# A change to a kernel

A Trainium2 kernel in Tile for eight cores. Each change is traced through the code before it is run; then its result is given, and at the end why.

## The inputs

From the reference program:

~~~python
kernel_name = 'mk_seq_preln_d1_jaxref_r8_2bed22'
~~~

The reference program's inputs, by name, type and shape, before any split over the cores:

~~~text
L0_attn_x: bfloat16 [2, 2048, 128]
L0_attn_in_proj_w: bfloat16 [128, 512]
L0_attn_conv_w: bfloat16 [256, 4]
L0_attn_conv_b: bfloat16 [256]
L0_attn_x_proj_w: bfloat16 [256, 40]
L0_attn_dt_proj_w: bfloat16 [8, 256]
L0_attn_dt_proj_b: bfloat16 [256]
L0_attn_A_log: bfloat16 [256, 16]
L0_attn_D: bfloat16 [256]
L0_attn_out_proj_w: bfloat16 [256, 128]
L0_attn_ln_g: bfloat16 [128]
L0_attn_ln_b: bfloat16 [128]
L0_ffn_centroids: bfloat16 [8, 128]
L0_ffn_gamma: bfloat16 [8, 128]
L0_ffn_beta: bfloat16 [8, 128]
L0_ffn_W1: bfloat16 [8, 512, 128]
L0_ffn_b1: bfloat16 [8, 512]
L0_ffn_W2: bfloat16 [8, 128, 512]
L0_ffn_b2: bfloat16 [8, 128]
~~~

## The kernel

This version passes the check below.

~~~python
from concourse import mybir
import concourse.bass as bass
F32 = mybir.dt.float32
BF = mybir.dt.bfloat16
U32 = mybir.dt.uint32
AF = mybir.ActivationFunctionType
OP = mybir.AluOpType
RG = [list(range(8))]
NCH = 4
TC = 512
TL = 64
PAD = 32
EPS = 1e-5
NEG = -1e30
DLY = 2
LOOK = 4
def input_shard_spec():
    return {
        "L0_attn_dt_proj_w": (None, "core_b"),
        "L0_attn_dt_proj_b": ("core_b",),
        "L0_attn_A_log": ("core_b", "hbm"),
        "L0_attn_D": ("core_b",),
    }
def kernel(tc, ins, outs):
    nc = tc.nc
    V, S, G, PE, SY = nc.vector, nc.scalar, nc.gpsimd, nc.tensor, nc.sync
    I = {k[3:]: v[tuple(slice(None) for _ in v.shape)] for k, v in ins.items()}
    out = outs[0][:, :, :]
    from contextlib import ExitStack
    with ExitStack() as st:
        P = st.enter_context(tc.sbuf_pool(name="const", bufs=1))
        W = st.enter_context(tc.sbuf_pool(name="work", bufs=2))
        DR = st.enter_context(tc.tile_pool(name="dr", bufs=1, space=bass.MemoryType.DRAM))
        PJ = st.enter_context(tc.psum_pool(name="pj", bufs=3))
        YP = st.enter_context(tc.psum_pool(name="yp", bufs=1))
        TR = st.enter_context(tc.psum_pool(name="tr", bufs=1))
        HP = st.enter_context(tc.psum_pool(name="hp", bufs=2))
        MO = st.enter_context(tc.psum_pool(name="mo", bufs=1))
        xb = P.tile([128, PAD + NCH * TC], BF, name="xb")
        wt = P.tile([128, 8, 1024], BF, name="wt")
        ys = P.tile([128, NCH, 8, TL], BF, name="ys")
        yr = P.tile([128, NCH, 8, TL], BF, name="yr")
        fs_ = P.tile([128, NCH, 128], BF, name="fs_")
        fin = P.tile([128, NCH, 8, 128], BF, name="fin")
        st.enter_context(tc.manual_schedule())
        cc = st.enter_context(tc.collective(replica_groups=RG, shared_outs=[xb[:, PAD:], wt[:], yr[:], fin[:]], sems=3 * NCH + 1))
        SX, SW, SYR, SF = cc.sems[0:NCH], cc.sems[NCH], cc.sems[NCH + 1:2 * NCH + 1], cc.sems[2 * NCH + 1:3 * NCH + 1]
        one = P.tile([128, 1], F32, name="one")
        G.memset(one[:], 1.0)
        idf = P.tile([128, 128], F32, name="idf")
        G.memset(idf[:], 1.0)
        G.affine_select(out=idf[:], in_=idf[:], compare_op=OP.is_equal, fill=0.0, base=0,
                        pattern=[[-1, 128]], channel_multiplier=1)
        nh = P.tile([128, 8], F32, name="nh")
        G.memset(nh[:], -0.5)
        iou = P.tile([128, 8], U32, name="iou")
        G.iota(iou[:], pattern=[[1, 8]], base=0, channel_multiplier=0)
        mb = P.tile([128, 8, 512], BF, name="mb")
        ohT = [P.tile([128, 128], BF, name=f"ohT{k}") for k in range(2)]
        nid = P.tile([8, 8], F32, name="nid")
        pidg = G.partition_id()
        gb = (pidg >> 1) & 1
        go = 1 - gb
        G.tensor_scalar(nid[:], idf[0:8, 0:8], 1.0, -NEG, OP.subtract, OP.mult)
        for t in ohT:
            G.memset(t[:], 0.0)
        G.memset(mb[:, 0:4, :], 0.0)
        x0 = P.tile([128, 2, 4, 128], BF, name="x0")
        xv0 = I["attn_x"].rearrange("b (c p k) d -> b c p k d", c=NCH, k=4)
        SY.dma_start(out=x0[:, 0], in_=xv0[0, 0])
        SY.dma_start(out=x0[:, 1], in_=xv0[1, 0])
        rowa = P.tile([6, 128], BF, name="rowa")
        rows = P.tile([24, 128], BF, name="rows")
        alog = P.tile([128, 8], BF, name="alog")
        cwb = P.tile([128, 2, 512], BF, name="cwb")
        dtw = P.tile([8, 128], BF, name="dtw")
        ip = P.tile([128, 2, 2, 128], BF, name="ip")
        wx = P.tile([128, 2, 40], BF, name="wx")
        S.dma_start(out=rowa[0:1, :], in_=I["attn_ln_g"].unsqueeze(0))
        S.dma_start(out=cwb[:].rearrange("p b f -> p (b f)"),
                    in_=I["attn_conv_w"].rearrange("d k -> (d k)").unsqueeze(0).broadcast_to((128, 1024)))
        S.dma_start(out=rowa[1:2, :], in_=I["attn_ln_b"].unsqueeze(0))
        S.dma_start(out=rowa[2:4, :], in_=I["attn_conv_b"].rearrange("(b d) -> b d", b=2))
        S.activation(one[:], one[:], AF.Sqrt)
        S.dma_start(out=rowa[4:5, :], in_=I["attn_dt_proj_b"].unsqueeze(0))
        S.dma_start(out=rowa[5:6, :], in_=I["attn_D"].unsqueeze(0))
        S.dma_start(out=dtw[:], in_=I["attn_dt_proj_w"][:, :])
        SY.dma_start(out=wx[:], in_=I["attn_x_proj_w"].rearrange("(b d) c -> d b c", b=2))
        SY.dma_start(out=ip[:].rearrange("p z b d -> p (z b d)"), in_=I["attn_in_proj_w"][:, :])
        pid = SY.partition_id()
        xt = P.tile([128, NCH, 128], BF, name="xt")
        xv = I["attn_x"].rearrange("b (c r t) d -> b r t c d", c=NCH, r=8)
        SY.dma_start(out=xt[0:64, :, :], in_=xv[0, bass.ds(pid, 1)].squeeze(0))
        SY.dma_start(out=xt[64:128, :, :], in_=xv[1, bass.ds(pid, 1)].squeeze(0))
        SY.dma_start(out=alog[:], in_=I["attn_A_log"][:, :])
        w1r = P.tile([128, 4, 128], BF, name="w1r")
        SY.dma_start(out=w1r[:], in_=I["ffn_W1"][bass.ds(pid, 1)].squeeze(0).rearrange("(k f) d -> f k d", k=4))
        w2r = P.tile([128, 512], BF, name="w2r")
        SY.dma_start(out=w2r[:], in_=I["ffn_W2"][bass.ds(pid, 1)].squeeze(0))
        b1t = P.tile([8, 512], BF, name="b1t")
        SY.dma_start(out=b1t[:], in_=I["ffn_b1"][:, :])
        SY.dma_start(out=rows[0:8, :], in_=I["ffn_gamma"][:, :])
        SY.dma_start(out=rows[8:16, :], in_=I["ffn_beta"][:, :])
        SY.dma_start(out=rows[16:24, :], in_=I["ffn_centroids"][:, :])
        wo = P.tile([128, 2, 128], BF, name="wo")
        SY.dma_start(out=wo[:], in_=I["attn_out_proj_w"].rearrange("(b d) m -> d b m", b=2))
        b2 = P.tile([128, 128], BF, name="b2")
        wrm = P.tile([128, 512], BF, name="wrm")
        V.memset(wrm[:], 0.0)
        V.memset(b2[:], 0.0)
        SY.dma_start(out=b2[0:8, :], in_=I["ffn_b2"][:, :])
        idb = P.tile([128, 128], BF, name="idb")
        sel = P.tile([16, 8, 128], BF, name="sel")
        avg = P.tile([128, 128], F32, name="avg")
        V.memset(xb[:, 0:PAD], 0.0)
        V.memset(avg[:], 1.0 / 128)
        V.tensor_copy(idb[:], idf[:])
        pidv = V.partition_id()
        va = (pidv >> 2) & 1
        vb = (pidv >> 1) & 1
        vo = 1 - vb
        vh = pidv & 1
        V.tensor_copy(sel[:], idb[0:16, 0:8].unsqueeze(2).broadcast_to((16, 8, 128)))
        def warm(k):
            for _ in range(k):
                w = PJ.tile([128, 512], F32, name="wps", tag="pj")
                PE.matmul(w[:], wrm[:, 0:128], wrm[:], start=True, stop=True)
        def lnstat(src, name):
            st6 = P.tile([128, 4, 6], F32, name="st" + name)
            mv = P.tile([128, 4, 2], F32, name="mv" + name)
            for c in range(4):
                V.bn_stats(st6[:, c, :], src[:, c, :])
            for c in range(4):
                V.bn_aggr(mv[:, c, :], st6[:, c, :])
            rs = P.tile([128, 2, 4], F32, name="rs" + name)
            V.tensor_scalar(rs[:, 0, :], mv[:, :, 1], 1.0 + EPS, EPS * EPS, OP.mult, OP.add)
            V.tensor_scalar(rs[:, 1, :], mv[:, :, 1], EPS, None, OP.add)
            return mv, rs
        warm(16)
        pa = P.tile([128, 6], F32, name="pa")
        pps0 = TR.tile([128, 6], BF, name="pps0", tag="tr")
        PE.transpose(pps0[:], rowa[:], idb[0:6, 0:6])
        xh = P.tile([128, 4, 128], F32, name="xh")
        x0o = x0[:, bass.ds(va, 1)].squeeze(1)
        mv0, rs0 = lnstat(x0o, "a")
        rq0 = P.tile([128, 2, 4], F32, name="rq0")
        S.activation(rq0[:], rs0[:], AF.Sqrt)
        am = P.tile([128, 8], F32, name="am")
        S.activation(am[:], alog[:], AF.Exp)
        S.activation(one[:], one[:], AF.Silu)
        wk = P.tile([128, 2, 4, 128], BF, name="wk")
        for j, v in ((0, gb), (1, go)):
            G.tensor_tensor(wk[:, j, :, :], ip[:, 0, bass.ds(v, 1), :].broadcast_to((128, 4, 128)),
                            cwb[:, bass.ds(v, 1), :].squeeze(1).rearrange("p (d k) -> p k d", k=4), OP.mult)
        wxx = P.tile([128, 2, 24], BF, name="wxx")
        for s, v in ((0, vb), (1, vo)):
            V.tensor_copy(wxx[:, s, 0:8], wx[:, bass.ds(v, 1), 0:8].squeeze(1))
            V.tensor_copy(wxx[:, s, 8:24].rearrange("p (s n) -> p s n", s=2),
                          wx[:, bass.ds(v, 1), 8:40].squeeze(1).rearrange("p (s h n) -> p s h n", s=2, h=2)[:, :, bass.ds(vh, 1), :].squeeze(2))
        wdT = P.tile([8, 2, 128], BF, name="wdT")
        wdp = HP.tile([8, 2, 128], BF, name="wdp", tag="hp")
        for s in range(2):
            PE.transpose(wdp[:, s, :], wxx[:, s, 0:8], idb[:])
        rr0 = P.tile([128, 2, 4], F32, name="rr0")
        V.reciprocal(rr0[:], rq0[:])
        tph = [PJ.tile([128, 2, 128], F32, name="tp", tag="pj") for _ in range(2)]
        for k in range(4):
            V.tensor_scalar(xh[:, k, :], x0o[:, k, :], mv0[:, k, 0:1], rr0[:, 0, k:k + 1], OP.subtract, OP.mult)
            PE.transpose(tph[k // 2][:, k % 2, :], xh[:, k, :], idf[:])
        V.tensor_copy(pa[:], pps0[:])
        LNG, LNB, DTB, DD = pa[:, 0:1], pa[:, 1:2], pa[:, 4:5], pa[:, 5:6]
        V.tensor_copy(wdT[:], wdp[:])
        xb0 = xb[:, PAD:PAD + TC].rearrange("p (t k) -> p k t", k=4)
        V.tensor_scalar(xb0[:, 0:2, :], tph[0][:], LNG, LNB, OP.mult, OP.add)
        S.activation(xb0[:, 2:4, :], tph[1][:], AF.Identity, scale=LNG, bias=LNB)
        CB = P.tile([128, 2], F32, name="cb")
        V.tensor_copy(CB[:, 0:1], pa[:, 2:4][:, bass.ds(vb, 1)])
        V.tensor_copy(CB[:, 1:2], pa[:, 2:4][:, bass.ds(vo, 1)])
        wdq = HP.tile([128, 2, 128], F32, name="wdq", tag="hp")
        for s in range(2):
            PE.matmul(wdq[:, s, :], wdT[:, s, :], dtw[:], start=True, stop=True)
        wd = P.tile([128, 2, 2, 128], BF, name="wd")
        V.tensor_copy(wd[:, 0], wdq[:])
        V.tensor_tensor(wd[:, 1], wdq[:], wd[:, 0], OP.subtract)
        mv, rsb = lnstat(xt, "b")
        rr = P.tile([128, 2, 4], F32, name="rr")
        G.tensor_tensor(rr[:].rearrange("p a c -> p (a c)"), rsb[:].rearrange("p a c -> p (a c)"), nh[:], OP.pow)
        G.memset(mb[:, 4:8, :], 0.0)
        def mbrow(*es):
            for e in es:
                G.tensor_scalar(mb[0:8, e, :], b1t[:], idf[0:8, e:e + 1], nid[:, e:e + 1], OP.mult, OP.add)
        mbrow(0, 1, 2)
        V.tensor_scalar(am[:], am[:], -1.0, None, OP.mult)
        wz = P.tile([128, 128], BF, name="wz")
        V.tensor_copy(wz[:], ip[:, 1, bass.ds(vb, 1), :].squeeze(1))
        xs = P.tile([128, NCH, 2, 4, TL], BF, name="xs")
        tpx = MO.tile([128, 3, 128], F32, name="tpx", tag="mop")
        def xn_prep():
            for c in range(1, NCH):
                V.tensor_scalar(xh[:, c, :], xt[:, c, :], mv[:, c, 0:1], rr[:, 0, c:c + 1], OP.subtract, OP.mult)
                PE.transpose(tpx[:, c - 1, :], xh[:, c, :], idf[:])
        def xn_send(c):
            src = tpx[:, c - 1, :].rearrange("p (a t) -> p a t", a=2).unsqueeze(2).broadcast_to((128, 2, 4, TL))
            V.tensor_scalar(xs[:, c], src, LNG, LNB, OP.mult, OP.add)
            dst = xb[:, PAD + c * TC:PAD + (c + 1) * TC].rearrange("p (r t) -> p r t", r=8)
            inc = cc.remote_dma_broadcast_einops(dst, xs[:, c].rearrange("p a x t -> p (a x) t"), remote_sem=SX[c],
                                                 rearrange="R p S f -> S p R f")
            cc.wait_inc(SX[c], inc, acquire=[xb[:, PAD + c * TC:PAD + (c + 1) * TC]])
        ddg = P.tile([128, 128], BF, name="ddg")
        dh = P.tile([128, 1], F32, name="dh")
        cen = P.tile([128, 8], F32, name="cen")
        pc = P.tile([128, 24], F32, name="pc")
        GAM, BET, CEN = pc[:, 0:8], pc[:, 8:16], pc[:, 16:24]
        def late_params():
            V.tensor_scalar(dh[:], DD, 0.5, None, OP.mult)
            V.tensor_scalar(ddg[:], idb[:], dh[:], None, OP.mult)
            pps = TR.tile([128, 24], BF, name="pps", tag="tr")
            PE.transpose(pps[:], rows[:], idb[0:24, 0:24])
            V.tensor_copy(pc[:], pps[:])
            cm = TR.tile([128, 8], F32, name="cm", tag="tr")
            PE.matmul(cm[:], avg[:], CEN, start=True, stop=True)
            V.tensor_tensor(cen[:], CEN, cm[:], OP.subtract)
        uo = P.tile([128, NCH, TC], BF, name="uo")
        ux = P.tile([128, NCH, TC], BF, name="ux")
        zs = P.tile([128, NCH, TC], F32, name="zs")
        dbc = P.tile([16, NCH, TC], BF, name="dbc")
        de = P.tile([128, NCH, TC], F32, name="de")
        du = P.tile([128, NCH, TC], BF, name="du")
        xv1 = P.tile([128, NCH, 128], F32, name="xv1")
        def conv(c, s):
            dst = (uo, ux)[s]
            ps = PJ.tile([128, TC], F32, name="ps", tag="pj")
            for k in range(4):
                o = PAD + c * TC - 3 + k
                PE.matmul(ps[:], wk[:, s, k, :], xb[:, o:o + TC], start=(k == 0), stop=(k == 3))
            S.activation(dst[:, c, :], ps[:], AF.Silu, bias=CB[:, s:s + 1])
        def zproj(c):
            ps = PJ.tile([128, TC], F32, name="ps", tag="pj")
            PE.matmul(ps[:], wz[:], xb[:, PAD + c * TC:PAD + (c + 1) * TC], start=True, stop=True)
            S.activation(zs[:, c, :], ps[:], AF.Silu)
        dps = {}
        def dtproj(c):
            ps = PJ.tile([128, TC], F32, name="psd", tag="pj")
            for i, (x, s, j) in enumerate(((uo, 0, 0), (uo, 0, 1), (ux, 1, 0), (ux, 1, 1))):
                PE.matmul(ps[:], wd[:, j, s, :], x[:, c, :], start=(i == 0), stop=(i == 3))
            dps[c] = ps
        xps = {}
        def xproj(c):
            ps = PJ.tile([16, TC], F32, name="psx", tag="pj")
            PE.matmul(ps[:], wxx[:, 0, 8:24], uo[:, c, :], start=True, stop=False)
            PE.matmul(ps[:], wxx[:, 1, 8:24], ux[:, c, :], start=False, stop=True)
            xps[c] = ps
            if c > 0:
                S.activation(dbc[:, c, :], ps[:], AF.Copy)
        def softplus(c):
            S.activation(de[:, c, :], dps[c][:], AF.Softplus, bias=DTB)
            (V if c <= 1 else G).tensor_tensor(du[:, c, :], de[:, c, :], uo[:, c, :], OP.mult)
        bc = {}
        scr = {}
        def bstore(c):
            scr[c] = DR.tile([16, TC], BF, name=f"scr{c}")
            SY.dma_start(out=scr[c][:], in_=dbc[:, c, :])
        def bload(c, *parts, after=None):
            for s in parts:
                bc[c, s] = W.tile([128, 4, TC], BF, name=f"bc{s}")
                ld = SY.dma_start(out=bc[c, s][:], in_=scr[c][s * 4:s * 4 + 4, :].unsqueeze(0).broadcast_to((128, 4, TC)))
                if after is not None:
                    tc.add_manual_dep(ld.ins, after.ins.name, mybir.DependencyInfo(mybir.DependencyClass.Sync, mybir.DependencyReason.DATA),
                                      reason="keeps the DMA queues free for the exchange")
        das, hh, yps = {}, {}, {}
        def expo(c, n):
            da = W.tile([128, TC], F32, name="da", bufs=8)
            S.activation(da[:], de[:, c, :], AF.Exp, scale=am[:, n:n + 1])
            das[c, n] = da
        bps = {}
        def bsel(n):
            bps[n] = HP.tile([128, TC], F32, name="bp", tag="hp")
            PE.matmul(bps[n][:], sel[:, n, :], dbc[:, 0, :], start=True, stop=True)
        dbs = {}
        def dbu(c, n):
            db = W.tile([128, TC], BF, name="db", bufs=4)
            V.tensor_tensor(db[:], du[:, c, :], bps[n][:] if c == 0 and n < 4 else bc[c, n // 4][:, n % 4, :], OP.mult)
            dbs[c, n] = db
        def scan(c, n):
            h = W.tile([128, TC], BF, name="h", bufs=12)
            q = W.tile([128, TC], BF, name="q", bufs=8)
            init = 0.0 if c == 0 else hh[c - 1, n][:, TC - 1:TC]
            si[c, n] = V.tensor_tensor_scan(h[:], das[c, n][:], dbs[c, n][:], init, OP.mult, OP.add)
            hh[c, n] = h
            G.tensor_tensor(q[:], h[:], bc[c, 2 + n // 4][:, n % 4, :], OP.mult)
            qs[c, n] = q
        qs, si = {}, {}
        def acc(i):
            c, n = i // 8, i % 8
            if n == 0:
                yps[c] = YP.tile([128, TC], F32, name="yp")
                PE.matmul(yps[c][:], ddg[:], uo[:, c, :], start=True, stop=False)
            PE.matmul(yps[c][:], idb[:], qs[c, n][:], start=False, stop=(n == 7))
        def yout(c):
            V.tensor_tensor(ys[:, c].rearrange("p s t -> p (s t)"), yps[c][:], zs[:, c, :], OP.mult)
            inc = cc.remote_dma_broadcast_einops(yr[:, c], ys[:, c], remote_sem=SYR[c], rearrange="R p S f -> S p R f")
            cc.wait_inc(SYR[c], inc, acquire=[yr[:, c]])
        m = {}
        def moe_steps(c):
            d = m[c] = {}
            t = lambda name, sh, dt=F32: d.setdefault(name, W.tile(sh, dt, name=name))
            def proj():
                d["po"] = TR.tile([128, 128], F32, name="po", tag="tr")
                for a in range(2):
                    for k in range(4):
                        PE.matmul(d["po"][a * 64:(a + 1) * 64, :], yr[:, c, 4 * a + k, :], wo[:, k // 2, :], start=(k == 0), stop=(k == 3))
                V.tensor_tensor(t("x1", [128, 128])[:], d["po"][:], xv1[:, c, :], OP.add)
                tp = TR.tile([128, 128], F32, name="tpf", tag="tr")
                PE.transpose(tp[:], d["x1"][:], idf[:])
                S.activation(t("xT", [128, 128])[:], tp[:], AF.Copy)
                d["sc"] = TR.tile([128, 8], F32, name="sc", tag="tr")
                PE.matmul(d["sc"][:], d["xT"][:], cen[:], start=True, stop=True)
            def stats():
                V.bn_stats(t("s6", [128, 6])[:], d["x1"][:])
            def aggr():
                V.bn_aggr(t("m2", [128, 2])[:], d["s6"][:])
            def var():
                r2, m2 = t("r2", [128, 2]), d["m2"]
                V.tensor_scalar(r2[:, 0:1], m2[:, 1:2], 1.0 + EPS, EPS * EPS, OP.mult, OP.add)
                V.tensor_scalar(r2[:, 1:2], m2[:, 1:2], EPS, None, OP.add)
                G.tensor_tensor(t("r3", [128, 2])[:], r2[:], nh[:, 0:2], OP.pow)
            def norm():
                x1, m2, r3 = d["x1"], d["m2"], d["r3"]
                V.tensor_scalar(t("f", [128, 128])[:], x1[:], m2[:, 0:1], r3[:, 1:2], OP.subtract, OP.mult)
                V.tensor_scalar(t("fb", [128, 128], BF)[:], x1[:], m2[:, 0:1], r3[:, 0:1], OP.subtract, OP.mult)
                fbp = PJ.tile([128, 128], BF, name="fbp", tag="pj")
                PE.transpose(fbp[:], d["fb"][:], idb[:])
                S.activation(t("fbT", [128, 128], BF)[:], fbp[:], AF.Copy)
                t("he", [128, 8, 128], BF)
            def affine(*es):
                for e in es:
                    k = (2, 2, 0, (0, 1, 1, 2)[e % 4])[c]
                    if k == 0:
                        S.activation(d["he"][:, e, :], d["fbT"][:], AF.Identity, scale=GAM[:, e:e + 1], bias=BET[:, e:e + 1])
                    else:
                        (V, G)[k - 1].tensor_scalar(d["he"][:, e, :], d["fbT"][:], GAM[:, e:e + 1], BET[:, e:e + 1], OP.mult, OP.add)
            def resid():
                V.tensor_tensor(d["x1"][:], d["x1"][:], d["f"][:], OP.add)
            def top():
                V.tensor_copy(t("scs", [128, 8])[:], d["sc"][:])
                V.max(t("mx", [128, 8])[:], d["scs"][:])
            def gate():
                V.tensor_scalar(t("al", [128, 1])[:], d["mx"][:, 0:1], d["r3"][:, 1:2], None, OP.mult)
                S.activation(d["al"][:], d["al"][:], AF.Exp, scale=-1.0)
            def topi():
                V.max_index(t("ix", [128, 8], U32)[:], d["mx"][:], d["scs"][:])
            def onehot():
                V.tensor_tensor(t("oh", [128, 8], BF)[:], iou[:], d["ix"][:, 0:1].broadcast_to((128, 8)), OP.is_equal)
                ohp = PJ.tile([8, 128], BF, name="ohp", tag="pj")
                PE.transpose(ohp[:], d["oh"][:], idb[:])
                S.activation(ohT[c % 2][0:8, :], ohp[:], AF.Copy)
                t("hd", [128, 32, 128], BF)
            def gate0():
                V.tensor_scalar(d["al"][:], d["al"][:], 1.0, None, OP.add)
            def gate1():
                V.reciprocal(d["al"][:], d["al"][:])
            e = lambda *ks: (lambda: [m5(c, k) for k in ks])
            if c == NCH - 1:
                for f in (proj, stats, top, aggr, topi, var, onehot, norm, lambda: affine(*range(8)), resid, gate, gate0, gate1):
                    f()
                return {0: [e(k) for k in range(9)] + [lambda: m6(c)]}
            h = lambda *ks: (lambda: affine(*ks))
            return {6: [proj], 7: [stats], 8: [aggr], 9: [var, top], 10: [topi], 11: [norm], 12: [onehot, h(0, 1)], 13: [resid], 14: [gate, h(2, 3)],
                    16: [e(0), h(4, 5)], 17: [e(1)], 18: [gate0, e(2), h(6, 7)], 19: [gate1, e(3)], 20: [e(4)], 21: [e(5)], 22: [e(6)],
                    23: [e(7)], 24: [e(8)], 25: [lambda: m6(c)]}
        def m5(c, e):
            d = m[c]
            if e < 8:
                hp = HP.tile([128, 4, 128], F32, name="hp", tag="hp")
                for k in range(4):
                    PE.matmul(hp[:, k, :], wt[:, e, k * 128:(k + 1) * 128], d["he"][:, e, :], start=True, stop=False)
                    PE.matmul(hp[:, k, :], mb[:, e, k * 128:(k + 1) * 128], ohT[c % 2][:], start=False, stop=True)
                S.activation(d["hd"][:, e * 4:e * 4 + 4, :], hp[:], AF.Relu)
            if e == 0:
                d["mo"] = MO.tile([128, 128], F32, name="mop", tag="mop")
                PE.matmul(d["mo"][:], ohT[c % 2][:], b2[:], start=True, stop=False)
            else:
                for j in range(4 * (e - 1), 4 * e):
                    PE.matmul(d["mo"][:], d["hd"][:, j, :], wt[:, e - 1, 512 + (j % 4) * 128:512 + (j % 4 + 1) * 128],
                              start=False, stop=(j == 31))
        ov = out.rearrange("b (c r t) d -> c b t r d", c=NCH, r=8)
        def m6(c):
            d = m[c]
            V.scalar_tensor_tensor(fs_[:, c, :], d["mo"][:], d["al"][:], d["x1"][:], OP.mult, OP.add)
            inc = cc.remote_dma_broadcast_einops(fin[:, c], fs_[:, c], remote_sem=SF[c], repeat="R p f -> S p R f")
            cc.wait_inc(SF[c], inc, acquire=[fin[:, c]])
            for b in range(2):
                (SY, S)[b if c == NCH - 1 else 0].dma_start(out=ov[c, b], in_=fin[b * 64:(b + 1) * 64, c])
        wn = P.tile([128, 1024], BF, name="wn")
        def weights():
            for j, src in ((0, [w1r[:, k, :] for k in range(4)]), (1, [w2r[:, k * 128:(k + 1) * 128] for k in range(4)])):
                t1 = TR.tile([128, 512], BF, name="t1", tag="tr")
                for k in range(4):
                    PE.transpose(t1[:, k * 128:(k + 1) * 128], src[k], idb[:])
                V.tensor_copy(wn[:, j * 512:(j + 1) * 512], t1[:])
        def weights_send():
            inc = cc.remote_dma_broadcast_einops(wt[:], wn[:], remote_sem=SW, repeat="R p f -> S p R f")
            cc.wait_inc(SW, inc, acquire=[wt[:]])
        def xres(c):
            V.tensor_scalar(xv1[:, c, :], xt[:, c, :], mv[:, c, 0:1], rr[:, 1, c:c + 1], OP.subtract, OP.mult)
            G.tensor_tensor(xv1[:, c, :], xv1[:, c, :], xt[:, c, :], OP.add)
        conv(0, 0)
        conv(0, 1)
        S.activation(one[:], one[:], AF.Softplus)
        dtproj(0)
        xn_prep()
        xproj(0)
        xn_send(1)
        V.tensor_copy(dbc[:, 0, :], xps[0][:])
        bstore(0)
        bload(0, 2, 1)
        bsel(0)
        bsel(1)
        softplus(0)
        dbu(0, 0)
        for n in range(8):
            expo(0, n)
        block = [lambda: (bsel(2), conv(1, 0)), lambda: (bsel(3), conv(1, 1), zproj(0)),
                 lambda: (conv(2, 0), xproj(1), bstore(1)), lambda: (bload(0, 3), bload(1, 0, 2, 1, 3), conv(2, 1), zproj(1)),
                 lambda: (conv(3, 0), conv(3, 1)), lambda: (zproj(2), zproj(3)),
                 lambda: (dtproj(1), softplus(1), dtproj(2), softplus(2)),
                 lambda: (dtproj(3), softplus(3), [expo(1, k) for k in range(LOOK)])]
        order = {4: (0,), 5: (1, 2), 6: (3, 4), 7: (5,)}
        steps = {}
        def moe(slot):
            for p in range(NCH):
                if p in steps:
                    for f in steps[p].get(slot - 16 * (p + 1), ()):
                        f()
        for c in range(NCH):
            if c > 0:
                steps[c - 1] = moe_steps(c - 1)
            for n in range(8):
                i = c * 8 + n
                last = c == 0 and n == 7
                if i + 1 < NCH * 8 and not last:
                    dbu((i + 1) // 8, (i + 1) % 8)
                moe(2 * i)
                if i == 0:
                    scan(c, n)
                    xn_send(2)
                    xn_send(3)
                    mbrow(3, 4)
                else:
                    scan(c, n)
                if i == 1:
                    weights()
                    weights_send()
                    late_params()
                    mbrow(5, 6, 7)
                if c == 0:
                    block[n]()
                    for k in order.get(n, ()):
                        acc(k)
                    if n >= 4:
                        xres(n - 4)
                else:
                    acc(i - DLY)
                    if i + LOOK < NCH * 8:
                        expo((i + LOOK) // 8, (i + LOOK) % 8)
                    if n == 1:
                        yout(c - 1)
                    if n == 2 and c < 3:
                        xproj(c + 1)
                        bstore(c + 1)
                    if 3 <= n < 7 and c + 1 < NCH:
                        bload(c + 1, (0, 2, 1, 3)[n - 3], after=si[c, n])
                if last:
                    dbu(1, 0)
                moe(2 * i + 1)
        for i in range(NCH * 8 - DLY, NCH * 8):
            acc(i)
        yout(NCH - 1)
        for i in range(2 * NCH * 8, 2 * NCH * 8 + 10):
            moe(i)
        for f in moe_steps(NCH - 1)[0]:
            f()
~~~

## The check

Each version is built for the chip and then run in the instruction-level simulator with its race detector on. The run must end, and the outputs must be finite and agree with the reference within bounds. A version can fail by a data race, a semaphore race, a deadlock, NaN or inf, wrong values, a read of memory that it has not written, or a refusal by the build. The simulator fills memory that was never written with NaN and refuses most reads of bytes that still belong to an earlier tile. Tile gives a tile its slot at its first write; tiles of one tag take their slots in the order in which the code first writes them, while other ready work may be reordered; a deadlock over slots is found when the kernel is built.

## Change 1, to the kernel above

~~~diff
--- before.py
+++ after.py
@@ -82,11 +82,11 @@
         S.dma_start(out=rowa[1:2, :], in_=I["attn_ln_b"].unsqueeze(0))
         S.dma_start(out=rowa[2:4, :], in_=I["attn_conv_b"].rearrange("(b d) -> b d", b=2))
         S.activation(one[:], one[:], AF.Sqrt)
-        S.dma_start(out=rowa[4:5, :], in_=I["attn_dt_proj_b"].unsqueeze(0))
-        S.dma_start(out=rowa[5:6, :], in_=I["attn_D"].unsqueeze(0))
-        S.dma_start(out=dtw[:], in_=I["attn_dt_proj_w"][:, :])
         SY.dma_start(out=wx[:], in_=I["attn_x_proj_w"].rearrange("(b d) c -> d b c", b=2))
         SY.dma_start(out=ip[:].rearrange("p z b d -> p (z b d)"), in_=I["attn_in_proj_w"][:, :])
+        SY.dma_start(out=rowa[4:5, :], in_=I["attn_dt_proj_b"].unsqueeze(0))
+        SY.dma_start(out=rowa[5:6, :], in_=I["attn_D"].unsqueeze(0))
+        SY.dma_start(out=dtw[:], in_=I["attn_dt_proj_w"][:, :])
         pid = SY.partition_id()
         xt = P.tile([128, NCH, 128], BF, name="xt")
         xv = I["attn_x"].rearrange("b (c r t) d -> b r t c d", c=NCH, r=8)
@@ -147,7 +147,6 @@
         S.activation(rq0[:], rs0[:], AF.Sqrt)
         am = P.tile([128, 8], F32, name="am")
         S.activation(am[:], alog[:], AF.Exp)
-        S.activation(one[:], one[:], AF.Silu)
         wk = P.tile([128, 2, 4, 128], BF, name="wk")
         for j, v in ((0, gb), (1, go)):
             G.tensor_tensor(wk[:, j, :, :], ip[:, 0, bass.ds(v, 1), :].broadcast_to((128, 4, 128)),
@@ -173,6 +172,7 @@
         xb0 = xb[:, PAD:PAD + TC].rearrange("p (t k) -> p k t", k=4)
         V.tensor_scalar(xb0[:, 0:2, :], tph[0][:], LNG, LNB, OP.mult, OP.add)
         S.activation(xb0[:, 2:4, :], tph[1][:], AF.Identity, scale=LNG, bias=LNB)
+        S.activation(one[:], one[:], AF.Silu)
         CB = P.tile([128, 2], F32, name="cb")
         V.tensor_copy(CB[:, 0:1], pa[:, 2:4][:, bass.ds(vb, 1)])
         V.tensor_copy(CB[:, 1:2], pa[:, 2:4][:, bass.ds(vo, 1)])
@@ -250,8 +250,10 @@
             PE.matmul(ps[:], wxx[:, 0, 8:24], uo[:, c, :], start=True, stop=False)
             PE.matmul(ps[:], wxx[:, 1, 8:24], ux[:, c, :], start=False, stop=True)
             xps[c] = ps
-            if c > 0:
+            if c > 1:
                 S.activation(dbc[:, c, :], ps[:], AF.Copy)
+        def xcopy(c):
+            V.tensor_copy(dbc[:, c, :], xps[c][:])
         def softplus(c):
             S.activation(de[:, c, :], dps[c][:], AF.Softplus, bias=DTB)
             (V if c <= 1 else G).tensor_tensor(du[:, c, :], de[:, c, :], uo[:, c, :], OP.mult)
@@ -420,9 +422,9 @@
         dbu(0, 0)
         for n in range(8):
             expo(0, n)
-        block = [lambda: (bsel(2), conv(1, 0)), lambda: (bsel(3), conv(1, 1), zproj(0)),
-                 lambda: (conv(2, 0), xproj(1), bstore(1)), lambda: (bload(0, 3), bload(1, 0, 2, 1, 3), conv(2, 1), zproj(1)),
-                 lambda: (conv(3, 0), conv(3, 1)), lambda: (zproj(2), zproj(3)),
+        block = [lambda: (bsel(2), bsel(3), conv(1, 0), conv(1, 1), zproj(0)), lambda: conv(2, 0),
+                 lambda: (conv(2, 1), zproj(1)), lambda: (weights(), bload(0, 3), weights_send(), xproj(1), conv(3, 0), conv(3, 1)),
+                 lambda: (xcopy(1), bstore(1), bload(1, 0, 2, 1, 3)), lambda: (zproj(2), zproj(3), late_params()),
                  lambda: (dtproj(1), softplus(1), dtproj(2), softplus(2)),
                  lambda: (dtproj(3), softplus(3), [expo(1, k) for k in range(LOOK)])]
         order = {4: (0,), 5: (1, 2), 6: (3, 4), 7: (5,)}
@@ -449,9 +451,6 @@
                 else:
                     scan(c, n)
                 if i == 1:
-                    weights()
-                    weights_send()
-                    late_params()
                     mbrow(5, 6, 7)
                 if c == 0:
                     block[n]()
~~~

### Trace

1. The diff, hunk by hunk.
 - Hunk 1: the DMAs into `rowa[4:5]`, `rowa[5:6]` and `dtw` move from the S queue to the SY queue, behind `wx` and `ip`.
 - Hunks 2 and 3: the `AF.Silu` on `one` moves behind the Identity write of `xb0[:, 2:4, :]`.
 - Hunk 4: `xproj(1)` no longer copies to `dbc`. A new `xcopy(c)` does it on VectorE, from a PSUM tile of tag `pj`.
 - Hunk 5: `block` is regrouped. It now holds `bsel`, `conv`, `weights`, `weights_send`, `late_params`, `xproj(1)`, `xcopy(1)`, `bstore(1)` and the loads.
 - Hunk 6: `weights()`, `weights_send()` and `late_params()` leave the `i == 1` branch, and `mbrow(5, 6, 7)` stays.

2. Hunk 1. Who writes `rowa` before `PE.transpose(pps0[:], rowa[:], idb[0:6, 0:6])`? Row 0, row 1 and rows 2-3 come from S; rows 4 and 5 come from SY. All six rows are written earlier in the text, by DMAs on tracked tiles, so the transpose waits for each of them. Two issuing queues raise no ordering question, because the partitions are disjoint. `dtw` is first read in the `wdq` matmuls, also later. The sources have the same dtype as the destinations (BF tiles loaded by HWDGE before and after), so no cast is added.

3. Hunks 2 and 3. `one` is read and written only by warming activations (`Sqrt`, `Silu`, `Softplus`). Its Silu still precedes `conv(0, 0)` and the `Softplus` call. No output reads `one`. The move changes table loads only.

4. Hunk 4. `xcopy(c)` is `V.tensor_copy(dbc[:, c, :], xps[c][:])`: a PSUM read of [16, 512] F32 into BF in SBUF. The Trainium skill (PSUM) lets VectorE read PSUM. For c = 0 the copy remains the explicit line, for c = 1 it is `xcopy(1)`, and for c = 2, 3 the condition `c > 1` keeps the ScalarE copy. Each `dbc` slice has a writer.

5. Does holding `xps[1]` across block 3 jam tag `pj`, with three slots? The writes in block 3 are `psx` for c = 1, then `ps` for `conv(3, 0)` and `ps` for `conv(3, 1)`: three tiles. Their predecessors were `conv(2, 0)`, `conv(2, 1)` and `zproj(1)`, each evacuated by an S activation already in the program. The next `pj` tile is `zproj(2)` in block 5, and `xcopy(1)` stands in block 4, in front of it. The slot of `psx` is freed by an instruction earlier than its next writer. No cycle.

6. Tag `hp` has two slots. The order is `bps[0]`, `bps[1]`, then in block 0 `bps[2]`, `bps[3]`. `bps[0]` is read by `dbu(0, 0)` before the loop. `bps[1]` is read by `dbu(0, 1)` at i = 0, which precedes `block[0]()`. Both readers stand in front of the writers that need the slots. Then `dbu(0, 2)` at i = 1 and `dbu(0, 3)` at i = 2 read existing tiles.

7. Broadcast loads. At i = 3, `dbu(0, 4)` reads `bc[0, 1]`, loaded before the loop. At i = 4, `scan(0, 4)` reads `bc[0, 3]`, loaded in block 3 at n = 3. `bstore(1)` in block 4 follows `xcopy(1)`, and the four chunk-1 loads follow it. Their first reader is `dbu(1, 0)` in the `last` branch at n = 7. Each `bc` tag has two buffers, for c = 0 and c = 1, so these loads need no release.

8. `weights()` in block 3 writes `wn` through two `tr` tiles, one slot, each copied out before the next. `weights_send()` follows in the same lambda. Its broadcasts now come later than the SX ones, as before, on their own semaphore `SW`. The reader of `wt`, `m5(0, 0)`, is in the step at slot 32, far later.

9. `late_params()` writes `dh`, `ddg`, `pc` and `cen`. Counting the `block` entries: 0 is the `bsel(2), bsel(3), ...` lambda, 1 is `conv(2, 0)`, 2 is `conv(2, 1), zproj(1)`, 3 has the weights, 4 has `xcopy(1)`, 5 is `(zproj(2), zproj(3), late_params())`, 6 and 7 are the dt projections. So these four tiles are first written at n = 5.

10. Are all readers later than n = 5? `cen` is read in `proj`, which `steps[0]` runs at slot 22, thus i = 11. `GAM` and `BET` are read in `affine`, later still. Those close.

11. `ddg` is read in `acc`: `if n == 0:` then `PE.matmul(yps[c][:], ddg[:], uo[:, c, :], start=True, stop=False)`. When is `acc(0)` called? The unchanged table is `order = {4: (0,), 5: (1, 2), ...}`. At c = 0, n = 4 the code runs `block[4]()`, then `for k in order.get(n, ()): acc(k)`, which is `acc(0)`, with i // 8 = 0 and i % 8 = 0. That reads all of `ddg`.

12. Does any other line write `ddg` before that? Its only writer is `V.tensor_scalar(ddg[:], idb[:], dh[:], None, OP.mult)` in `late_params`. Its only call is now in block 5, one trip later. Previously it was at i = 1. Dependencies are recorded in the order of the code, so the later VectorE write becomes a write-after-read against the matmul and cannot supply it. On every core and every schedule, the matmul reads 128 × 128 BF values that no instruction has written.

13. How this appears: `ddg` comes from the `const` pool and has had no first write, so it has no contents at the matmul. The read is of never-written memory. Were it let through, the NaN fill would enter `yp` for chunk 0 and spread by `yout(0)`, but the unwritten read comes first.

14. Weighing. The queue moves, the PSUM slots, the chunk-1 path and the weight broadcast all close. The certain fault is `acc(0)` at n = 4 reading `ddg` before `late_params()` at n = 5. It depends on no timing. The forecast is a failure by reading memory never written, with NaN on the way as the lesser alternative.

Verdict before the run: it reads memory that it has not written, or goes out of bounds (chance of passing: 3 in 100).

### Result

The version read memory that it had not written, or went out of bounds.

~~~text
concourse.bass_interp.WorkerFailure: Worker process crashed during simulation: 1 (exit code 1), 2 (exit code 1), 3 (exit code 1), 4 (exit code 1), 5 (exit code 1), 6 (exit code 1), 7 (exit code 1), 8 (exit code 1)
Worker 1 raised RuntimeError: Attempt to read data for sbuf tensor ddg_313 (id: 57) accessed memory that's uninitialized
(The other workers' errors are in this exception's `raised`, and on stderr.)
~~~

## Trying a fix

Steps 11 to 13 found this fault. The message's `ddg_313` (id 57) is their `ddg`, and workers 1 to 8 are the eight cores. Moving `acc(0)` behind `block[5]()` supplies the order and keeps `late_params()` where the change put it.

~~~diff
--- before.py
+++ after.py
@@ -428,5 +428,5 @@
                  lambda: (dtproj(1), softplus(1), dtproj(2), softplus(2)),
                  lambda: (dtproj(3), softplus(3), [expo(1, k) for k in range(LOOK)])]
-        order = {4: (0,), 5: (1, 2), 6: (3, 4), 7: (5,)}
+        order = {5: (0, 1, 2), 6: (3, 4), 7: (5,)}
         steps = {}
         def moe(slot):
~~~

At n = 5 `block[5]()` runs before the `order` loop, so `ddg` is written ahead of `acc(0)`. The calls 0 to 5 still come once each and in order, and `acc(6)` follows at i = 8. The eight buffers of `q` hold all of chunk 0, so the later read jams no slot. The remaining risk is a fault in the moved weights or loads that the early crash hid; the counts of `pj`, `hp` and `tr` speak against one. Chance of passing: 93 in 100.

The patched version passed the check.

The run confirms that `acc(0)` behind `block[5]()` removes the unwritten read and that no hidden fault fails the check; the patched version was not run on a chip. The patch cures the fault. It gives up the place of the first two `yp` matmuls in trip n = 4, beside that trip's other work. By the code, `late_params()` at the end of `block[4]` would be another place to mend.

## Why change 1 failed

The rule that decides the case: Tile takes dependencies in code order, so a read is fed only by writes that stand before it in the code, and a later write becomes a write after that read. This follows from the check's view of written memory and from the order of the calls, and no timing enters.

In the passing kernel the call of `late_params()` at i = 1 stood three trips before `acc(0)`.

By the code, a chip would be harmed too (not run): the matmul would multiply `uo` by leftover SBUF bytes and put the result into chunk 0 of `yp`.

The trace in hindsight. The forecast was right, by the real cause. Steps 11 and 12 decided it, and both hold. Two side remarks are inexact, and the verdict rests on neither. Step 3 leaves out a writer of `one`, `G.memset(one[:], 1.0)`. Step 7 gives every `bc` tag a tile for c = 0, but `bc[0, 0]` is never loaded, because `dbu` reads `bps` for c = 0 and n < 4; its conclusion, that the chunk-1 loads need no release, stands.

Step 5's count of three `pj` tiles in block 3 holds too, because `weights()` in the same block uses tag `tr`.

The patched version's pass settles, in the simulator and for this version as a whole, the doubts about the `pj` and `hp` slots, the later weight broadcast, `xcopy(1)` and the moved DMAs. No step rested on left-out lines.

To carry over. When a helper that fills several constant tiles is moved later in an unrolled schedule, list every tile it writes and find each one's first reader by trip number, including readers called from an unchanged table such as `order`.
